# A change to a kernel

A Trainium2 kernel in raw Bass. Each change is traced through the code before it is run; then its result is given, and at the end why.

## The inputs

The reference program's inputs, by name, type and shape:

~~~text
L0_attn_x: float32 [2, 512, 256]
L0_attn_w_qkv: float32 [768, 256]
L0_attn_w_out: float32 [256, 256]
L0_ffn_Wg: float32 [16, 256]
L0_ffn_W1: float32 [16, 176, 256]
L0_ffn_W3: float32 [16, 176, 256]
L0_ffn_W2: float32 [16, 256, 176]
L0_ffn_Ws1: float32 [352, 256]
L0_ffn_Ws3: float32 [352, 256]
L0_ffn_Ws2: float32 [256, 352]
L0_c: float32 [2, 256]
L0_wmod: float32 [256, 1536]
L1_attn_Wq: float32 [256, 256]
L1_attn_bq: float32 [256]
L1_attn_Wk: float32 [16, 256]
L1_attn_bk: float32 [16]
L1_attn_Wv: float32 [16, 256]
L1_attn_bv: float32 [16]
L1_attn_Wo: float32 [256, 256]
L1_attn_bo: float32 [256]
L1_ffn_w12: float32 [8, 256, 256]
L1_ffn_w3: float32 [8, 256, 128]
L1_ffn_router_w: float32 [8, 256]
L1_ffn_expert_bias: float32 [8]
L1_ffn_sw1: float32 [1024, 256]
L1_ffn_sw2: float32 [1024, 256]
L1_ffn_sw3: float32 [256, 1024]
L1_c: float32 [2, 256]
L1_wmod: float32 [256, 1536]
~~~

## The kernel

This version passes the check below. Parts that the changes do not touch are left out, as marked.

~~~python
from contextlib import ExitStack
import numpy as np
import concourse.bass as bass
from concourse import mybir
F32 = mybir.dt.float32
F32R = mybir.dt.float32r
I32 = mybir.dt.int32
ACT = mybir.ActivationFunctionType
ALU = mybir.AluOpType
X = mybir.AxisListType.X
P = 128
B, S, D = 2, 512, 256
KC = D // P
NT = S // P
H, DH = 16, 16
UNITS = B * H
WIN = 64
KEYS0 = P + WIN
# ... lines 19 to 21 left out
VW = 2 * DH
OC = H * VW // P
ROWS = 4 * DH
# ... lines 25 to 31 stand in the diff
QUADS = UNITS // SLOTS
BQ = QUADS // B
WIDTH1 = [2 * P, 2 * P, 3 * P, 4 * P]
BANK1 = [(0, 0), (0, 2 * P), (1, 0), (2, 0)]
# ... lines 36 to 41 stand in the diff
SHT = [-(-n // P) for n in SHARED]
TILES = [SHT[l] + EXPERTS[l] * INTER[l] // P for l in range(2)]
GR = 16
EG = P // GR
HALVES = [n // EG for n in EXPERTS]
TW = 2 * D + D
# ... lines 48 to 54 stand in the diff
    with ctx:
        def sb(name, shape, dt=F32):
            return ctx.enter_context(nc.sbuf_tensor(name, shape, dt))
        def sem(name):
            return ctx.enter_context(nc.semaphore(name))
        PS = ctx.enter_context(nc.psum_tensor("PS", [P, 8, 512], F32))
        q_scr = [nc.dram_tensor(f"q{l}_scr", [UNITS, ROWSM, S], F32, kind="Internal").ap() for l in range(2)]
        k0_scr = nc.dram_tensor("k0_scr", [UNITS, 2, DH, S], F32, kind="Internal").ap()
        k1_scr = nc.dram_tensor("k1_scr", [B, 2, DH, S], F32, kind="Internal").ap()
        x = sb("x", [P, B, NT, D])
        ident = sb("ident", [P, P])
# ... lines 66 to 68 left out
        mask0T = maskR[:, 3 * KEYS0:5 * KEYS0]
        mask1 = maskR[:, 5 * KEYS0:5 * KEYS0 + 2 * P]
        mask1T = maskR[:, 5 * KEYS0 + 2 * P:]
# ... lines 72 to 78 stand in the diff
        modT = sb("modT", [P, 2, 8, B])
        gate = sb("gate", [P, 2, 2, B, D])
        w_raw = sb("w_raw", [P, KC, 3 * D])
        w_flat = w_raw[:, :, :].rearrange("p k n -> p (k n)").rearrange("p (c n) -> p c n", n=D)
        wqkv = [sb(f"wqkv_{n}", [P, KC, 3 * D], F32R) for n in ("hi", "lo")]
        wout = [[sb(f"wout{l}_{n}", [P, OC, D], F32R) for n in ("hi", "lo")] for l in range(2)]
        wq1 = [sb(f"wq1_{n}", [P, KC, D], F32R) for n in ("hi", "lo")]
# ... lines 86 to 97 left out
        nt_ = sb("nt", [P, B, NT])
        nm = sb("nm", [P, B, NT])
# ... lines 100 to 107 stand in the diff
        hR = [sb(f"h_{n}", [P, KC, B, S], F32R) for n in ("hi", "lo")]
        qkR = [sb(f"qk_{n}", [P, 4, S], F32R) for n in ("hi", "lo")]
        q0F = hF[:, :, :, :].rearrange("p k b t -> p (k b) t")
        qF = w_raw[:, :, :].rearrange("p k n -> p (k n)").rearrange("p (m t) -> p m t", t=S)
        qk = [sb(f"qk_slot{s}", [P, 2 * S + WIN], F32R) for s in range(SLOTS)]
# ... lines 113 to 128 stand in the diff
        xnb = [xn[:, :, :], o_parts[:, 0:2, :].rearrange("p a t -> p (a t)").rearrange("p (t d) -> p t d", d=D)]
        ytmp = xn
# ... lines 131 to 141 left out
        csel_raw = pr[1][0:SELK, 3 * KEYS0 + 3 * P:3 * KEYS0 + 5 * P]
        gact = [pr[b][:, 0:S] for b in range(B)]
# ... lines 144 to 150 stand in the diff
        wqkv_high = sem("wqkv_high")
        wqkv_ready = sem("wqkv_ready")
# ... lines 153 to 158 left out
        mod_ps = sem("mod_ps")
        modT_taken = sem("modT_taken")
        gate_taken = sem("gate_taken")
# ... lines 162 to 173 left out
        v_taken = sem("v_taken")
        v1_taken = sem("v1_taken")
        q0F_ready = sem("q0F_ready")
        qF_ready = sem("qF_ready")
# ... lines 178 to 184 stand in the diff
        lg_ps = sem("lg_ps")
        z_ready = sem("z_ready")
# ... lines 187 to 191 left out
        cB_ready = sem("cB_ready")
        out_written = sem("out_written")
# ... lines 194 to 201 stand in the diff
                "w0", "w1", "hi_w", "split", "g", "u", "silu", "gu", "hid", "hi", "lo", "w2",
# ... lines 203 to 208 left out
        def store_maxima(eng, l, b):
            for part, done in ((0, "mhi"), (1, "mlo")):
                eng.wait_ge(at[l][done], b + 1)
                eng.dma_start(q_scr[l][b * H:(b + 1) * H, ROWS + part, :].rearrange("u (t q) -> u t q", q=P),
                              mxT[part][:, b, :].bitcast(F32)).then_inc(at[l][f"mw{b}"], 16)
        @block.sync
        def _(sp):
            def load(name, dst, src):
                sp.dma_start(dst, src).then_inc(loaded[name], 16)
# ... lines 218 to 225 left out
            load("mask", mask_raw, io["mask"])
            load("csel", csel_raw, io["csel"])
# ... lines 228 to 234 stand in the diff
            load("bq", bq[:, :], io["bq"])
            load("bk", bk[:, :], io["bk"])
# ... lines 237 to 239 left out
            for n, (name, w) in enumerate((("wout0", OC), ("wq1", KC), ("wout1", OC))):
                if n:
                    sp.wait_ge(split, n)
                else:
                    sp.wait_ge(wqkv_ready, 1)
                load(name, w_flat[:, 0:w, :], io[name].rearrange("k p n -> p k n"))
            for b in range(B):
                for i, m in enumerate(ORDER0[b]):
                    u = b * H + 8 * (m % 2)
                    for part, done in ((0, qhi), (1, qlo)):
                        sp.wait_ge(done, 4 * b + i + 1)
                        src = qkR[part][:, m, :].bitcast(F32)
                        if m >= 2:
                            sp.dma_start(k0_scr[u:u + 8, part, :, :], src).then_inc(scr0_written[m], 16)
                        else:
# ... lines 255 to 281 stand in the diff
                sp.wait_ge(scr0_written[m], 16 * (4, 2)[m // 2] * B)
            load_attention(0)
            def load_ffn(l, p, s, i):
                if not (isinstance(p, int) and p == 0):
                    sp.wait_ge(ff[l]["split"], 2 * p + s - 1)
# ... lines 287 to 315 left out
            for b in range(B):
                for i in range(2):
                    sp.wait_ge(x_new, 2 * B * 3 + 2 * b + i + 1)
                    rows = slice(b * S + i * S // 2, b * S + (i + 1) * S // 2)
# ... lines 320 to 323 left out
        def _(pool):
            order = [0]
            def then(ins):
                order[0] += 1
                ins.then_inc(pool_order, 1)
                pool.wait_ge(pool_order, order[0])
            for tile in [cparts[:, :, :, :], V1[:, :, :, :], zeroR[:, :].bitcast(F32), k1[:, :, :].bitcast(F32)] \
                    + [t[:, :].bitcast(F32) for t in qk] + [t[:, :, :] for t in Vs]:
                nc.gpsimd.memset(tile, 0.0).then_inc(consts, 1)
            pool.wait_ge(loaded["ident"], 16)
            nc.gpsimd.tensor_copy(identR[:, :], ident[:, :]).then_inc(consts, 1)
            pool.wait_ge(loaded["mask"], 16)
            for to, (start, end) in ((0, (0, 2)), (2, (1, 3)), (4, (2, 5))):
                nc.gpsimd.tensor_copy(maskR[:, to * KEYS0:(to + end - start) * KEYS0],
                                      mask_raw[:, start * KEYS0:end * KEYS0]).then_inc(consts, 1)
            pool.wait_ge(loaded["csel"], 16)
            nc.gpsimd.tensor_copy(cselR[:, :, :].rearrange("p h q -> p (h q)"), csel_raw).then_inc(consts, 1)
            pool.wait_ge(consts, CONSTS - 10)
            for tile in [V1[:, :, :, DH:DH + 1]] + [t[:, :, DH:DH + 1] for t in Vs]:
                nc.gpsimd.memset(tile, 1.0).then_inc(consts, 1)
            for i, rows in enumerate([k1[ROWS:ROWSM, :, :]] + [t[ROWS:ROWSM, S + WIN:] for t in qk]):
                pool.wait_ge(consts, CONSTS - 5 + i)
                nc.gpsimd.memset(rows.bitcast(F32), 1.0).then_inc(consts, 1)
            pool.wait_ge(consts, CONSTS)
            for name, pair, raw in (("wout0", wout[0], w_flat[:, 0:OC, :]), ("wq1", wq1, w_flat[:, 0:KC, :]),
                                    ("wout1", wout[1], w_flat[:, 0:OC, :])):
                pool.wait_ge(loaded[name], 16)
                then(nc.gpsimd.tensor_copy(pair[0][:, :, :], raw))
                nc.gpsimd.tensor_tensor(pair[1][:, :, :], raw, pair[0][:, :, :].bitcast(F32), ALU.subtract)\
                    .then_inc(split, 1)
# ... lines 354 to 387 stand in the diff
                    pool.wait_ge(f[f"w{s}"], 16)
# ... lines 389 to 393 left out
            def early_unit(l, u, b):
                f = ff[l]
                pool.wait_ge(f["hi"], u + 1)
# ... lines 397 to 412 left out
        def _(pe):
            def ge(s, value):
                if not (isinstance(value, int) and value <= 0):
                    pe.wait_ge(s, value)
# ... lines 417 to 424 left out
            def shifts(l, j, bank):
                col = (0, 1, 3, 4)[j // 2] * D + (j % 2) * P
                for k in range(KC):
                    ins = nc.tensor.matmul(PS[:, bank, (l * 8 + j) * B:(l * 8 + j + 1) * B], wmod[l][:, k, col:col + P],
                                           sc[:, l, k, :], start=k == 0, stop=k == KC - 1)
                return ins
            pe.wait_ge(sc_done, 1)
            pe.wait_ge(loaded["wmod0a"], 16)
            for j in range(4):
                ins = shifts(0, j, 7)
            ins.then_inc(mod_ps, 1)
            def shifts_rest0():
                pe.wait_ge(loaded["wmod0b"], 16)
                for j in range(4, 8):
                    ins = shifts(0, j, 7)
                ins.then_inc(mod_ps, 1)
            def shifts1():
                pe.wait_ge(loaded["wmod1"], 16)
                for j in range(8):
                    ins = shifts(1, j, 7)
                ins.then_inc(mod_ps, 1)
            def gates(l):
                pe.wait_ge(scb_done, l + 1)
                if l == 0:
                    pe.wait_ge(loaded["wmod0b"], 16)
                    pe.wait_ge(v_taken, 2 * B)
                for g in range(2):
                    for b in range(B):
                        col = (2, 5)[g] * D
                        for k in range(KC):
                            ins = nc.tensor.matmul(PS[:, GATE_BANK[l] + g, b * D:(b + 1) * D],
                                                   scb[:, k * B + b, :],
                                                   wmod[l][:, k, col:col + D], start=k == 0, stop=k == KC - 1)
                ins.then_inc(mod_ps, 1)
# ... lines 459 to 474 left out
            def project0(b, m):
# ... lines 476 to 482 left out
                bank = BANK0[b][m]
# ... lines 484 to 493 left out
            def project1(b, m):
# ... lines 495 to 502 left out
                bank = BANKS1[b][m]
# ... lines 504 to 516 left out
            def scores(l, g, s, b):
# ... lines 518 to 520 left out
                if l == 0:
                    k = qkR[0][:, bass.ds(2 + (g - BQ * b) // 2, 1), :].rearrange("p m t -> p (m t)")
                    for t in range(NT):
                        bank, col = 2 * (s % 2) + t // 2, (t % 2) * KEYS0
# ... lines 525 to 535 left out
                for qt in range(NT):
                    bank, col = BANK1[qt]
# ... lines 538 to 552 left out
            def maxima_pass(l, beside):
# ... lines 554 to 558 left out
                for b in range(B):
# ... lines 560 to 570 left out
                    with pe.Fori(BQ * b + 1, BQ * (b + 1)) as g:
# ... lines 572 to 583 stand in the diff
                            nc.tensor.matmul(PS[:, bank, 0:2 * KEYS0], identR[:, :], mask0T, start=True, stop=True)
                        ins = nc.tensor.matmul(PS[:, bank, col:col + KEYS0], qk[s][:, S + WIN + kb * P:S + WIN + (kb + 1) * P],
                                               qk[s][:, kb * P:kb * P + KEYS0], start=False, stop=True,
# ... lines 587 to 631 stand in the diff
                    for c in chunks:
                        for i, (a, w) in enumerate(PASSES):
# ... lines 634 to 636 left out
                                                   skip_group_check=not first)
# ... lines 638 to 672 stand in the diff
                project0(0, m)
            maxima_pass(0, ([next0(m) for m in range(4)], [next0(4), [], next0(5), []]))
            values_pass(0)
            def out_projection(l):
                zero(*range(Y_BANK[1], Y_BANK[1] + 2))
                project_out(l, 0, range(OC), True, range(1, NT))
                pe.wait_ge(at[l]["ol"], QUADS - 1)
                project_out(l, 1, range(OC - 1), False)
                pe.wait_ge(at[l]["ol"], QUADS)
                project_out(l, 1, range(OC - 1, OC), False)
            def logits(l):
                E = EXPERTS[l]
# ... lines 685 to 710 left out
            def ffn(l):
# ... lines 712 to 776 left out
                    down(p, 0, 1)
                else:
                    down(p - 1, 1, 1)
            out_projection(0)
            shifts_rest0()
            norm_transposes(1)
            zero(0, 1, 2, 3)
            logits(0)
            ffn(0)
# ... lines 786 to 799 left out
        def _(act):
            def ge(s, value):
                if not (isinstance(value, int) and value <= 0):
                    act.wait_ge(s, value)
            act.wait_ge(loaded["ct"], 16)
            nc.scalar.activation(sc[:, :, :, :], ct[:, :, :, :], ACT.Silu).then_inc(sc_done, 1)
            def gates(l):
                act.wait_ge(mod_ps, (2, 5)[l])
                bank = GATE_BANK[l]
                for g in range(2):
                    nc.scalar.activation(gate[:, l, g, :, :].rearrange("p b d -> p (b d)"), PS[:, bank + g, :],
                                         ACT.Copy, scale=2.0).then_inc(gate_taken, 1)
# ... lines 812 to 872 left out
            act.wait_ge(at[0]["s"], 2 * H)
            def q0_high(ms):
                for m in ms:
                    act.wait_ge(scr0_written[m], 16 * (4, 2)[m // 2])
                    act.wait_ge(q0F_ready, m + 1)
                    nc.scalar.activation(qkR[0][:, m, :], q0F[:, m, :], ACT.Copy).then_inc(qhi, 1)
# ... lines 879 to 881 left out
            take_v(1)
# ... lines 883 to 925 stand in the diff
                    act.wait_ge(cT_ps, 2 * l + b + 1)
                    nc.scalar.activation(cT[:, b, :], PS[0:SELK, 6 + b, :], ACT.Copy).then_inc(cT_ready, 1)
            def take_table(l):
                for i in range(HALVES[l] * B):
                    act.wait_ge(cB_ps, l * HALVES[0] * B + i + 1)
                    nc.scalar.activation(cB[i % B][i // B], PS[:, 6 + i % B, :], ACT.Copy).then_inc(cB_ready, 1)
# ... lines 932 to 1002 left out
            def take_q1(b, m):
                act.wait_ge(proj, 6 * B + 4 * b + m + 1)
                bank = ((0, 1, 2), (7, 6, 7))[b][m]
# ... lines 1006 to 1036 left out
        def _(dve):
            order = [0]
            def then(ins):
                order[0] += 1
                ins.then_inc(dve_order, 1)
                dve.wait_ge(dve_order, order[0])
            def ge(s, value):
                if not (isinstance(value, int) and value <= 0):
                    dve.wait_ge(s, value)
            tt, ts, stt = nc.vector.tensor_tensor, nc.vector.tensor_scalar, nc.vector.scalar_tensor_tensor
# ... lines 1047 to 1060 left out
            def norm(n):
# ... lines 1062 to 1071 left out
                stt(nm[:, :, :], mv[:, :, :, 0], -1.0, r, ALU.mult, ALU.mult).then_inc(rs_ready, 1)
                for t in range(NT):
                    ins = ts(xnb[0][:, t, :], x[:, 0, t, :], mv[:, 0, t, 0:1], rs[:, 0, t:t + 1], ALU.subtract, ALU.mult)
                ins.then_inc(xn_ready[0], 1)
                if n == 0:
                    dve.wait_ge(wqkv_high, 1)
                    tt(wqkv[1][:, :, :], w_raw[:, :, :], wqkv[0][:, :, :].bitcast(F32), ALU.subtract).then_inc(wqkv_ready, 1)
                    first_modulation()
                if n == 1:
                    modulation_rest0()
                if n == 2:
                    modulation1()
                dve.wait_ge(xt_ready, 2 * n + 1)
                for c in range(KC):
                    ts(hF[:, c, 0, :], PS[:, 4 + c, :], modT[:, l, j + 2 + c, 0:1], modT[:, l, j + c, 0:1],
                       ALU.mult, ALU.add).then_inc(h_ready[0], 1)
# ... lines 1088 to 1092 left out
            flatT = modT[:, :, :, :].rearrange("p l j b -> p (l j b)")
            def first_modulation():
                dve.wait_ge(mod_ps, 1)
                then(nc.vector.tensor_copy(flatT[:, 0:4 * B], PS[:, 7, 0:4 * B]))
                scales = modT[:, 0, 2:4, :]
                ts(scales, scales, 1.0, None, ALU.add).then_inc(modT_taken, 1)
                dve.wait_ge(modT_taken, 1)
            def modulation_rest0():
                dve.wait_ge(mod_ps, 3)
                then(nc.vector.tensor_copy(flatT[:, 4 * B:8 * B], PS[:, 7, 4 * B:8 * B]))
                scales = modT[:, 0, 6:8, :]
                ts(scales, scales, 1.0, None, ALU.add).then_inc(modT_taken, 1)
                dve.wait_ge(modT_taken, 2)
            def modulation1():
                dve.wait_ge(shifts1_taken, 1)
                for j in (2, 6):
                    scales = modT[:, 1, j:j + 2, :]
                    ts(scales, scales, 1.0, None, ALU.add).then_inc(modT_taken, 1)
                dve.wait_ge(modT_taken, 4)
# ... lines 1112 to 1120 stand in the diff
            norm(0)
            def maxima(l, g, s):
# ... lines 1123 to 1125 left out
                if l == 0:
                    for i in range(2):
                        ge(a["s"], 2 * u + i + 1)
                        nc.vector.tensor_reduce(nmx[:, bass.ds(NT * u + 2 * i, 2)],
                                                PS[:, 2 * h + i, 0:2 * KEYS0].rearrange("p (t k) -> p t k", k=KEYS0),
                                                X, ALU.max, negate=True).then_inc(a["mxd"], 1)
                    return
                for bank, qt, k, w in ((0, 0, 2, 2 * P), (1, 2, 1, 3 * P), (2, 3, 1, 4 * P)):
                    ge(a["s"], 3 * u + bank + 1)
                    nc.vector.tensor_reduce(nmx[:, bass.ds(NT * u + qt, k)],
                                            PS[:, 3 * h + bank, 0:k * w].rearrange("p (t k) -> p t k", k=w),
                                            X, ALU.max, negate=True).then_inc(a["mxd"], 1)
            def max_low(l, b):
                a = at[l]
# ... lines 1140 to 1159 stand in the diff
            def maxima_rest(l, b):
                with dve.Fori(BQ * b + 1, BQ * (b + 1)) as g:
# ... lines 1162 to 1175 stand in the diff
                    ALU.mult, ALU.subtract).then_inc(qlo, 1)
            maxima_first(0, 0)
            maxima_rest(0, 0)
            for i, m in enumerate(ORDER0[1]):
                dve.wait_ge(qhi, 4 + i + 1)
                tt(qkR[1][:, m, :], q0F[:, m, :], qkR[0][:, m, :].bitcast(F32), ALU.subtract).then_inc(qlo, 1)
            maxima_first(0, 1)
            spread_silu(0)
            max_low(0, 0)
            maxima_rest(0, 1)
            max_low(0, 1)
            gate_steps(0)
            outputs_pass(0)
            def gated(l, which, banks, done, count):
                n = 2 * l + which
                aggregate = None
                for k in range(2 * B):
# ... lines 1193 to 1196 left out
                    tt(tmp, y, gate[:, l, which, b, :].unsqueeze(1).to_broadcast([P, 2, D]), ALU.mult).then_inc(y_gated, 1)
# ... lines 1198 to 1236 left out
            def combine_parts(c, E):
                rows = cparts[:, :, :, :].rearrange("p b t k -> p (b t) k")
                then(nc.vector.tensor_copy(cR[:, :, 0:E], c))
                hi = cR[:, :, 0:E].bitcast(F32)
                nc.vector.tensor_copy(rows[:, :, 0:E], hi)
                tt(rows[:, :, 16:16 + E], c, hi, ALU.subtract).then_inc(cp_ready, 1)
            def router0():
                E, G, T = EXPERTS[0], 4, B * NT
# ... lines 1245 to 1265 left out
            def router1():
                E, T = EXPERTS[1], B * NT
# ... lines 1268 to 1281 left out
            def ffn(l):
# ... lines 1283 to 1294 left out
                def pair(p, kind):
                    for s in range(2):
                        half = (s + SHT[l]) % HALVES[l] if routed(l, kind, s) else None
# ... lines 1298 to 1309 left out
                dve.wait_ge(f["lo"], 2 * TILES[l] - EU)
# ... lines 1311 to 1315 left out
            ffn(0)
# ... lines 1317 to 1323 stand in the diff
                    dve.wait_ge(qhi, 4 * B + 3 * b + m + 1)
                    tt(qkR[1][:, m, :], qF[:, m, :], qkR[0][:, m, :].bitcast(F32), ALU.subtract).then_inc(qlo, 1)
            def take_v1(b):
                dve.wait_ge(proj, 6 * B + 4 * b + 4)
                tt(V1[:, :, b, 0:DH], PS[:, (3, 6)[b], 0:NT * DH].rearrange("p (t d) -> p t d", d=DH),
                   bv[:, :].unsqueeze(1).to_broadcast([P, NT, DH]), ALU.add).then_inc(v1_taken, 1)
# ... lines 1330 to 1345 left out
def shape_tables():
# ... lines 1347 to 1351 left out
    causal = np.where(np.arange(P)[None, :] < q, 0.0, NEG)
    bandT = np.where((c >= q) & (c <= q + WIN), 0.0, NEG)
# ... lines 1354 to 1365 stand in the diff
def by_output_rows(w):
    w = np.pad(w.T.reshape(H, DH, D), ((0, 0), (0, VW - DH), (0, 0)))
# ... lines 1368 to 1376 left out
def kernel(**inputs):
# ... lines 1378 to 1381 left out
    arrays = {
# ... lines 1383 to 1391 left out
        "bq": np.ascontiguousarray(i["L1_attn_bq"].reshape(KC, P).T), "bk": np.tile(i["L1_attn_bk"], P // DH).reshape(P, 1),
# ... lines 1393 to 1401 left out
    io = {k: nc.dram_tensor(f"in_{k}", v.shape, F32, kind="ExternalInput").ap() for k, v in arrays.items()}
# ... lines 1403 to 1406 left out
~~~

## The check

Each version is built for the chip and then run in the instruction-level simulator with its race detector on. The run must end, and the outputs must be finite and agree with the reference within bounds. A version can fail by a data race, a semaphore race, a deadlock, NaN or inf, wrong values, a read of memory that it has not written, or a refusal by the build. The simulator fills memory that was never written with NaN and refuses most reads of bytes that still belong to an earlier tile.

## Change 1, to the kernel above

~~~diff
--- before.py
+++ after.py
@@ -25,7 +25,6 @@
 ROWSM = ROWS + 2
 MAX_BANK = [4, 6]
 Y_BANK = [0, 2]
-DEN = [[(0, S // 2, 7), (S // 2, S, 5)], [(0, S, 7)]]
 LOGIT_BANK = 5
 GATE_BANK = [6, 5]
 SLOTS = 4
@@ -36,6 +35,8 @@
 ORDER1 = [0, 1, 3, 2]
 SPAN1 = sum((NT - kb) * P for kb in range(NT))
 START1 = {kb: sum((NT - j) * P for j in ORDER1[:i]) for i, kb in enumerate(ORDER1)}
+O_BANK = [6, 7]
+SPAN0 = NT * KEYS0
 EXPERTS = [16, 8]
 INTER = [176, 128]
 SHARED = [352, 1024]
@@ -48,7 +49,7 @@
 SELK = 32
 EARLY = 2
 EU = 2 * EARLY
-CONSTS = 27
+CONSTS = 35
 RSQRT_MAGIC = float(0x5F3759DF)
 def build(nc, io, out):
     ctx = ExitStack()
@@ -72,7 +73,6 @@
         headmask = sb("headmask", [P, H])
         zeroR = sb("zeroR", [P, P], F32R)
         tri = sb("tri", [P, 16, 16])
-        esel = sb("esel", [P, P + 1])
         ct = sb("ct", [P, 2, KC, B])
         sc = sb("sc", [P, 2, KC, B])
         wmod = [sb(f"wmod{l}", [P, KC, 6 * D]) for l in range(2)]
@@ -100,8 +100,10 @@
         xn = sb("xn", [P, NT, D])
         hF = sb("hF", [P, KC, B, S])
         scb = hF[:, 0, 0, :].rearrange("p (n q) -> p n q", q=P)
-        gsign = [hF[:, 1, :, :].rearrange("p b t -> p (b t)"),
-                 wmod[0][:, :, :].rearrange("p k n -> p (k n)")[:, 0:2 * B * D]]
+        wmodF = [w[:, :, :].rearrange("p k n -> p (k n)") for w in wmod]
+        w_rawF = w_raw[:, :, :].rearrange("p k n -> p (k n)")
+        hFF = hF[:, :, :, :].rearrange("p k b t -> p (k b t)")
+        gsign = wmodF[0][:, 0:2 * B * D]
         cmpA, cmpB = (w.rearrange("p (t a b) -> p t a b", a=16, b=16)
                       for w in (wmod[0][:, :, :].rearrange("p k n -> p (k n)")[:, 0:B * NT * 16 * 16],
                                 hF[:, :, :, :].rearrange("p k b t -> p (k b t)")))
@@ -113,16 +115,18 @@
         k1 = sb("k1", [P, B, S], F32R)
         qm = [sb(f"q_masked{s}", [P, S], F32R) for s in range(SLOTS)]
         V = sb("V", [P, NT, UNITS, DH])
-        Vs = [sb(f"V_slot{s}", [P, NT, VW]) for s in range(SLOTS)]
+        Vs = [sb(f"V_slot{s}", [P, NT, VW]) for s in range(2 * SLOTS)]
         V1 = sb("V1", [P, NT, B, VW])
         nmx = sb("nmx", [P, UNITS * NT])
         mxT = [sb(f"mxT_{n}", [H * NT, B, P], F32R) for n in ("hi", "lo")]
         pr = [sb(f"pr{s}", [P, SPAN1]) for s in range(2)]
-        probs = [[pr[0], pr[1]] + [w_raw[:, i, :] for i in range(KC)],
-                 [pr[0], pr[1]] + [wmod[1][:, :, :].rearrange("p k n -> p (k n)")[:, i * SPAN1:(i + 1) * SPAN1]
-                                   for i in range(2)]]
+        probs = [[pr[0], pr[1], w_rawF[:, 0:SPAN0], w_rawF[:, SPAN0:], hFF[:, S:S + SPAN0], hFF[:, S + SPAN0:],
+                  wmodF[0][:, 2 * S:2 * S + SPAN0], wmodF[0][:, 2 * S + SPAN0:2 * S + 2 * SPAN0]],
+                 [pr[0], pr[1], wmodF[1][:, 0:SPAN1], wmodF[1][:, SPAN1:2 * SPAN1],
+                  wmodF[0][:, 0:SPAN1], wmodF[0][:, SPAN1:2 * SPAN1], w_rawF[:, 0:SPAN1], hFF[:, 0:SPAN1]]]
         o_parts = sb("o_parts", [P, 3, S])
-        oF, oR, oN = (o_parts[:, i, :] for i in range(3))
+        oF, oN = o_parts[:, 0, :], o_parts[:, 2, :]
+        rden = sb("rden", [P, NT * VW // 8])
         oT = [[w[:, :, :, :].rearrange("p k b t -> p (k b t)").rearrange("p (c t) -> p c t", t=S) for w in hR],
               [w[:, :, :] for w in qkR]]
         mask_raw = pr[1][:, 0:3 * KEYS0 + 3 * P]
@@ -144,7 +148,7 @@
         gu = [pr[b][:, S:2 * S] for b in range(B)]
         hid = [xn[:, 2 * b:2 * b + 2, :].rearrange("p t d -> p (t d)") for b in range(B)]
         hidR = [[qkR[a][:, b, :] for a in range(2)] for b in range(B)]
-        in_names = ["ct", "wmod0a", "wmod0b", "wmod1", "x0", "x1", "wqkv", "ident", "mask", "csel", "tri", "esel", "headmask", "wout0", "wq1",
+        in_names = ["ct", "wmod0a", "wmod0b", "wmod1", "x0", "x1", "wqkv", "ident", "mask", "csel", "tri", "headmask", "wout0", "wq1",
                     "wkv1", "wout1", "wg0", "wg1", "bq", "bk", "bv", "bo", "ebias"]
         loaded = {n: sem(f"ld_{n}") for n in in_names}
         consts = sem("consts")
@@ -178,7 +182,6 @@
         scr0_written = [sem(f"scr0_written{m}") for m in range(4)]
         scr1_written = sem("scr1_written")
         k1_loaded = sem("k1_loaded")
-        o_first = sem("o_first")
         y_ps = sem("y_ps")
         y_gated = sem("y_gated")
         x_new = sem("x_new")
@@ -194,8 +197,8 @@
         at = []
         for l in range(2):
             at.append({n: sem(f"at{l}_{n}") for n in (
-                "qk0", "qk1", "qk2", "qk3", "qm", "s", "mxd", "mt", "mhi", "mlo", "mw0", "mw1", "st", "p", "vs", "o", "oe", "den",
-                "rd", "od", "oh", "ol")})
+                "qk0", "qk1", "qk2", "qk3", "qm", "s", "mxd", "mt", "mhi", "mlo", "mw0", "mw1", "st", "p", "vs", "o", "oe",
+                "rd", "on", "od", "oz", "oh", "ol")})
         ff = []
         for l in range(2):
             ff.append({n: sem(f"ff{l}_{n}") for n in (
@@ -228,7 +231,6 @@
             load("wmod1", wmod[1][:, :, :], io["wmod1"].rearrange("(k p) n -> p k n", p=P))
             load("tri", tri[:, :, :], io["tri"])
             load("headmask", headmask[:, :], io["headmask"])
-            load("esel", esel[:, :], io["esel"])
             for l in range(2):
                 load(f"wg{l}", wg[l][:, :, :], io[f"wg{l}"].rearrange("k p n -> p k n"))
             load("wkv1", wkv1[:, :, :], io["wkv1"].rearrange("k p n -> p k n"))
@@ -255,27 +257,21 @@
                             for row in (2 * part, 2 * part + 1):
                                 sp.dma_start(q_scr[0][u:u + 8, row * DH:(row + 1) * DH, :], src)\
                                     .then_inc(scr0_written[m], 16)
-            def load_keys_major(l, g, s):
-                if not (isinstance(g, int) and g == 0):
-                    sp.wait_ge(at[l]["st"], (1, 2)[l] * (4 * g + s - 3))
-                u = 4 * g + s
-                sp.dma_start(qk[s][0:ROWSM, 0:S].bitcast(F32),
-                             q_scr[l][bass.ds(u, 1), :, :].rearrange("u r t -> (u r) t")).then_inc(at[l][f"qk{s}"], 16)
+            def load_keys_major(l, u):
+                s = u % SLOTS
+                if u >= SLOTS:
+                    sp.wait_ge(at[l]["st"], u - 3)
+                sp.dma_start(qk[s][0:ROWSM, 0:S].bitcast(F32), q_scr[l][u, :, :]).then_inc(at[l][f"qk{s}"], 16)
                 if l == 0:
-                    rows = k0_scr[bass.ds(u, 1), :, :, :].rearrange("u r d t -> (u r d) t")
-                    twice = bass.AP(rows.tensor, rows.offset, [[0, 2]] + list(rows.ap))
-                    sp.dma_start(qk[s][0:ROWS, S + WIN:].bitcast(F32), twice).then_inc(at[l][f"qk{s}"], 16)
+                    rows = k0_scr[u, :, :, :].rearrange("r d t -> (r d) t")
+                    for half in range(2):
+                        sp.dma_start(qk[s][half * ROWS // 2:(half + 1) * ROWS // 2, S + WIN:].bitcast(F32), rows)\
+                            .then_inc(at[l][f"qk{s}"], 16)
             def load_attention(l):
-                sp.wait_ge(at[l]["mw0"], 16 * 2)
-                for s in range(SLOTS):
-                    load_keys_major(l, 0, s)
-                with sp.Fori(1, BQ) as g:
-                    for s in range(SLOTS):
-                        load_keys_major(l, g, s)
-                sp.wait_ge(at[l]["mw1"], 16 * 2)
-                with sp.Fori(BQ, QUADS) as g:
-                    for s in range(SLOTS):
-                        load_keys_major(l, g, s)
+                for b in range(B):
+                    sp.wait_ge(at[l][f"mw{b}"], 16 * 2)
+                    for u in range(b * H, (b + 1) * H):
+                        load_keys_major(l, u)
             store_maxima(sp, 0, 0)
             sp.wait_ge(consts, CONSTS)
             for m in range(4):
@@ -354,34 +350,26 @@
             def ge(s, value):
                 if not (isinstance(value, int) and value <= 0):
                     pool.wait_ge(s, value)
-            def take_values(g, s):
-                u = 4 * g + s
-                ge(at[0]["o"], u - 3)
-                nc.gpsimd.tensor_tensor(Vs[s][:, :, 0:DH], V[:, :, bass.ds(u, 1), :].rearrange("p t u d -> p t (u d)"),
-                                        zeroR[:, 0:NT * DH].bitcast(F32).rearrange("p (t d) -> p t d", d=DH), ALU.add)\
-                    .then_inc(at[0]["vs"], 1)
-            def out_low(l, b, g):
-                ge(at[l]["oh"], g + 1)
-                c = bass.ds(g - BQ * b, 1)
-                nc.gpsimd.tensor_tensor(oT[b][1][:, c, :].rearrange("p c t -> p (c t)"), oN[:, :],
-                                        oT[b][0][:, c, :].rearrange("p c t -> p (c t)").bitcast(F32), ALU.subtract)\
+            def take_values(g):
+                if g >= 2:
+                    pool.wait_ge(at[0]["o"], g - 1)
+                for s in range(SLOTS):
+                    nc.gpsimd.tensor_tensor(Vs[SLOTS * (g % 2) + s][:, :, 0:DH], V[:, :, SLOTS * g + s, :],
+                                            zeroR[:, 0:NT * DH].bitcast(F32).rearrange("p (t d) -> p t d", d=DH), ALU.add)\
+                        .then_inc(at[0]["vs"], 1)
+            def out_low(l, g):
+                pool.wait_ge(at[l]["oh"], g + 1)
+                b, c = g // BQ, g % BQ
+                nc.gpsimd.tensor_tensor(oT[b][1][:, c, :], oN, oT[b][0][:, c, :].bitcast(F32), ALU.subtract)\
                     .then_inc(at[l]["ol"], 1)
             def attention(l):
-                def quad(g, b):
-                    if l == 0:
-                        for s in range(SLOTS):
-                            take_values(g, s)
-                    if b is not None:
-                        out_low(l, b, g - 2)
                 if l == 0:
                     pool.wait_ge(v_taken, 2 * B)
-                    quad(0, None)
-                    quad(1, None)
-                for b, (start, end) in enumerate(((2, BQ + 2), (BQ + 2, QUADS))):
-                    with pool.Fori(start, end) as g:
-                        quad(g, b)
-                out_low(l, B - 1, QUADS - 2)
-                out_low(l, B - 1, QUADS - 1)
+                    take_values(0)
+                for g in range(QUADS):
+                    if l == 0 and g + 1 < QUADS:
+                        take_values(g + 1)
+                    out_low(l, g)
             def weights_low(l, i, s):
                 f = ff[l]
                 if isinstance(i, int) and i < 2:
@@ -572,12 +560,13 @@
                         for s in range(SLOTS):
                             scores(l, g, s, b)
                 max_rows(l, 1)
-            def keys_major(l, g, s, b):
+            def keys_major(l, u):
                 a = at[l]
-                u = 4 * g + s
-                ge(a[f"qk{s}"], (32, 16)[l] * (g + 1))
+                s, b = u % SLOTS, u // H
+                pe.wait_ge(a[f"qk{s}"], (48, 16)[l] * (u // SLOTS + 1))
+                if u >= 2:
+                    pe.wait_ge(a["p"], u - 1)
                 if l == 0:
-                    ge(a["p"], u - 1)
                     for kb in range(NT):
                         bank, col = 2 * (s % 2) + kb // 2, (kb % 2) * KEYS0
                         if kb % 2 == 0:
@@ -587,45 +576,35 @@
                                                skip_group_check=True)
                     ins.then_inc(a["st"], 1)
                     return
-                for i, kb in enumerate(ORDER1):
-                    if i < 2:
-                        ge(a["p"], 2 * (u - 2) + i + 1)
+                for kb in ORDER1:
                     n = (NT - kb) * P
                     bank, col = 3 * (s % 2) + START1[kb] // S, START1[kb] % S
                     nc.tensor.matmul(PS[:, bank, col:col + n], k1[:, b, kb * P:(kb + 1) * P], qk[s][:, kb * P:S],
                                      start=True, stop=True)
                     ins = nc.tensor.matmul(PS[:, bank, col:col + P], identR[:, :], mask1T, start=False, stop=True,
                                            skip_group_check=True)
-                    if i in (0, NT - 1):
-                        ins.then_inc(a["st"], 1)
-            def values(l, g, h, b):
+                ins.then_inc(a["st"], 1)
+            def values(l, g):
                 a = at[l]
-                u = 4 * g + 2 * h
-                if h == 0:
-                    ge(a["oe"], g)
+                if g >= 2:
+                    pe.wait_ge(a["oe"], g - 1)
                 if l == 0:
-                    ge(a["vs"], u + 2)
-                ge(a["p"], (l + 1) * (u + 2))
+                    pe.wait_ge(a["vs"], SLOTS * (g + 1))
+                pe.wait_ge(a["p"], SLOTS * (g + 1))
                 for kb in range(NT):
-                    for s in (2 * h, 2 * h + 1):
+                    for s in range(SLOTS):
+                        slot = SLOTS * (g % 2) + s
                         if l == 0:
                             col, n = kb * KEYS0, min(KEYS0, S - kb * P)
-                            v = Vs[s][:, kb, :]
+                            v = Vs[slot][:, kb, :]
                         else:
                             col, n = START1[kb], S - kb * P
-                            v = V1[:, kb, b, :]
-                        ins = nc.tensor.matmul(PS[s * VW:(s + 1) * VW, 6, kb * P:kb * P + n], v, probs[l][s][:, col:col + n],
+                            v = V1[:, kb, g // BQ, :]
+                        ins = nc.tensor.matmul(PS[s * VW:(s + 1) * VW, O_BANK[g % 2], kb * P:kb * P + n], v,
+                                               probs[l][slot][:, col:col + n],
                                                start=kb == 0, stop=kb == NT - 1, skip_group_check=True,
                                                tile_position=(0, s * VW))
-                        if kb == NT - 1:
-                            ins.then_inc(a["o"], 1)
-            def denominators(l, g):
-                a = at[l]
-                ge(a["od"], g)
-                ge(a["oe"], g + 1)
-                for lo, hi, bank in DEN[l]:
-                    nc.tensor.matmul(PS[:, bank, 0:hi - lo], esel[:, 0:P], oF[:, lo:hi], start=True, stop=True)\
-                        .then_inc(a["den"], 1)
+                ins.then_inc(a["o"], 1)
             def project_out(l, b, chunks, first, tiles=range(NT)):
                 for t in tiles:
                     dst = PS[:, Y_BANK[b] + t // 2, (t % 2) * D:(t % 2 + 1) * D]
@@ -638,35 +617,25 @@
                     if t % 2 and chunks[-1] == OC - 1:
                         ins.then_inc(y_ps, 1)
             def values_pass(l):
-                def second(g, b):
-                    for h in range(2):
-                        for s in (2 * h, 2 * h + 1):
-                            if s < SLOTS - 2:
-                                keys_major(l, g, s + 2, b)
-                            elif isinstance(g, int) and g == BQ - 1:
-                                keys_major(l, g + 1, s + 2 - SLOTS, 1)
-                            elif not (isinstance(g, int) and g == QUADS - 1):
-                                keys_major(l, g + 1, s + 2 - SLOTS, b)
-                        if h == 0 and not (isinstance(g, int) and g == 0):
-                            denominators(l, g - 1)
-                        if l == 0 and isinstance(g, int) and g == 0 and h == 0:
-                            pe.wait_ge(gate_taken, 2)
-                        values(l, g, h, b)
                 for s in range(2):
-                    keys_major(l, 0, s, 0)
+                    keys_major(l, s)
                 if l == 0:
                     gates(0)
                 pe.wait_ge(at[l]["mlo"], B)
-                second(0, 0)
-                with pe.Fori(1, BQ - 1) as g:
-                    second(g, 0)
-                second(BQ - 1, 0)
-                with pe.Fori(BQ, QUADS - 1) as g:
-                    second(g, 1)
-                second(QUADS - 1, 1)
+                if l == 0:
+                    pe.wait_ge(gate_taken, 2)
+                for s in range(2, SLOTS):
+                    keys_major(l, s)
+                for g in range(1, QUADS):
+                    keys_major(l, SLOTS * g)
+                    keys_major(l, SLOTS * g + 1)
+                    values(l, g - 1)
+                    keys_major(l, SLOTS * g + 2)
+                    keys_major(l, SLOTS * g + 3)
+                values(l, QUADS - 1)
                 pe.wait_ge(split, (1, 3)[l])
+                pe.wait_ge(at[l]["ol"], BQ)
                 project_out(l, 0, range(OC), True, (0,))
-                denominators(l, QUADS - 1)
             def next0(*ms):
                 return [lambda m=m: project0(1, m) for m in ms]
             for m in range(6):
@@ -883,43 +852,27 @@
             max_high(0, 0)
             mask_rest(0, 1)
             max_high(0, 1)
-            def exponentials(l, g, s):
+            def exponentials(l, u):
                 a = at[l]
-                u = 4 * g + s
-                h = s % 2
-                ge(a["o"], u + 1 - SLOTS)
+                g, h, slot = u // SLOTS, u % 2, u % (2 * SLOTS)
+                if g >= 2 and u % SLOTS == 0:
+                    act.wait_ge(a["o"], g - 1)
+                act.wait_ge(a["st"], u + 1)
                 if l == 0:
-                    ge(a["st"], u + 1)
                     nc.scalar.activation(
-                        probs[l][s][:, 0:NT * KEYS0].rearrange("p (a k) -> p a k", k=2 * KEYS0),
+                        probs[l][slot][:, 0:SPAN0].rearrange("p (a k) -> p a k", k=2 * KEYS0),
                         PS[:, 2 * h:2 * h + 2, 0:2 * KEYS0], ACT.Exp)\
                         .then_inc(a["p"], 1)
                     return
                 flat = PS[:, 3 * h:3 * h + 3, :].rearrange("p a q -> p (a q)")
-                for i, (lo, hi) in enumerate(((0, S), (S, SPAN1))):
-                    ge(a["st"], 2 * u + i + 1)
-                    nc.scalar.activation(probs[l][s][:, lo:hi], flat[:, lo:hi], ACT.Exp).then_inc(a["p"], 1)
-            def out_high(l, b, g):
-                ge(at[l]["od"], g + 1)
-                nc.scalar.activation(oT[b][0][:, bass.ds(g - BQ * b, 1), :].rearrange("p c t -> p (c t)"), oN[:, :],
-                                     ACT.Copy).then_inc(at[l]["oh"], 1)
+                nc.scalar.activation(probs[l][slot][:, 0:SPAN1], flat[:, 0:SPAN1], ACT.Exp).then_inc(a["p"], 1)
             def attention(l):
-                def quad(g, b):
-                    for s in range(SLOTS):
-                        exponentials(l, g, s)
-                        if l == 0 and isinstance(g, int) and g == 0 and s == 1:
-                            gates(0)
-                        if s == 0 and b is not None:
-                            out_high(l, b, g - 2)
                 if l == 0:
                     act.wait_ge(split, 3)
-                quad(0, None)
-                quad(1, None)
-                for b, (start, end) in enumerate(((2, BQ + 2), (BQ + 2, QUADS))):
-                    with act.Fori(start, end) as g:
-                        quad(g, b)
-                out_high(l, B - 1, QUADS - 2)
-                out_high(l, B - 1, QUADS - 1)
+                for u in range(UNITS):
+                    exponentials(l, u)
+                    if l == 0 and u == 1:
+                        gates(0)
             attention(0)
             def take_rows(l):
                 for b in range(B):
@@ -1112,9 +1065,9 @@
             def gate_steps(l):
                 g = gate[:, l, :, :, :].rearrange("p g b d -> p (g b d)")
                 dve.wait_ge(gate_taken, 2 * (l + 1))
-                then(ts(gsign[l], g, 0.0, 0.5, ALU.is_ge, ALU.subtract))
+                then(ts(gsign, g, 0.0, 0.5, ALU.is_ge, ALU.subtract))
                 then(stt(g, g, -1.0, g, ALU.mult, ALU.max))
-                then(stt(g, g, 0.5, gsign[l], ALU.max, ALU.mult))
+                then(stt(g, g, 0.5, gsign, ALU.max, ALU.mult))
             for b in range(B):
                 dve.wait_ge(loaded[f"x{b}"], 16)
                 statistics(b, range(NT))(b + 1)
@@ -1140,20 +1093,24 @@
                 dve.wait_ge(a["mhi"], b + 1)
                 tt(mxT[1][:, b, :], PS[0:H * NT, MAX_BANK[l], 0:P], mxT[0][:, b, :].bitcast(F32), ALU.subtract)\
                     .then_inc(a["mlo"], 1)
-            def take_outputs(l, g):
+            def outputs(l, g):
                 a = at[l]
-                ge(a["od"], g)
-                ge(a["o"], 4 * g + 4)
-                nc.vector.tensor_copy(oF[:, l:], PS[:, 6, l:]).then_inc(a["oe"], 1)
-            def divide(l, g):
-                a = at[l]
-                n = len(DEN[l])
-                for i, (lo, hi, bank) in enumerate(DEN[l]):
-                    ge(a["den"], n * g + i + 1)
-                    nc.vector.reciprocal(oR[:, lo:hi], PS[:, bank, 0:hi - lo]).then_inc(a["rd"], 1)
-                ge(a["rd"], n * (g + 1))
+                blocks = oF.rearrange("p (j c) -> p j c", c=VW)
+                dve.wait_ge(a["o"], g + 1)
+                nc.vector.transpose(oF, PS[:, O_BANK[g % 2], :]).then_inc(a["oe"], 1)
+                dve.wait_ge(a["oe"], g + 1)
+                nc.vector.reciprocal(rden[:, :], blocks[:, :, DH]).then_inc(a["rd"], 1)
+                dve.wait_ge(a["rd"], g + 1)
+                tt(blocks[:, :, 0:DH], blocks[:, :, 0:DH], rden[:, :].unsqueeze(2).to_broadcast([P, NT * VW // 8, DH]),
+                   ALU.mult).then_inc(a["on"], 1)
+                dve.wait_ge(a["on"], g + 1)
                 ge(a["ol"], g)
-                tt(oN[:, :], oF[:, :], oR[:, :], ALU.mult).then_inc(a["od"], 1)
+                nc.vector.transpose(oN, oF).then_inc(a["od"], 1)
+                dve.wait_ge(a["od"], g + 1)
+                if l:
+                    nc.vector.memset(oN[:, 0:1], 0.0).then_inc(a["oz"], 1)
+                    dve.wait_ge(a["oz"], g + 1)
+                nc.vector.tensor_copy(oT[g // BQ][0][:, g % BQ, :], oN).then_inc(a["oh"], 1)
             def maxima_first(l, b):
                 for s in range(SLOTS):
                     maxima(l, BQ * b, s)
@@ -1162,14 +1119,8 @@
                     for s in range(SLOTS):
                         maxima(l, g, s)
             def outputs_pass(l):
-                if l:
-                    nc.vector.tensor_copy(oF[:, 0:1], esel[:, P:]).then_inc(o_first, 1)
-                    dve.wait_ge(o_first, 1)
-                take_outputs(l, 0)
-                divide(l, 0)
-                with dve.Fori(1, QUADS) as g:
-                    take_outputs(l, g)
-                    divide(l, g)
+                for g in range(QUADS):
+                    outputs(l, g)
             for m in range(4):
                 dve.wait_ge(qhi, m + 1)
                 stt(qkR[1][:, m, :], PS[:, m, :], SCALE if m < 2 else 1.0, qkR[0][:, m, :].bitcast(F32),
@@ -1317,7 +1268,6 @@
             norm(2)
             gate_steps(1)
             dve.wait_ge(loaded["bv"], 16)
-            dve.wait_ge(loaded["esel"], 16)
             dve.wait_ge(consts, CONSTS)
             def q1_low(b):
                 for m in range(3):
@@ -1354,12 +1304,10 @@
     mask = np.concatenate([first, later, bandT, causal, np.full((P, P), NEG), causal.T], 1).astype(np.float32)
     headmask = (q // DH == np.arange(H)[None, :] % (P // DH)).astype(np.float32)
     tri = np.broadcast_to(np.tril(np.ones((16, 16)), -1), (P, 16, 16)).astype(np.float32)
-    denominator = (q % VW == DH).astype(np.float32)
-    esel = np.concatenate([denominator * (q // VW == np.arange(P)[None, :] // VW), denominator], 1).astype(np.float32)
     k = np.arange(SELK)[:, None, None]
     expert = np.arange(2)[None, :, None] * EG + np.arange(P)[None, None, :] // GR
     csel = ((k == expert) | (k == 16 + expert)).astype(np.float32).reshape(SELK, 2 * P)
-    return {"ident": np.eye(P, dtype=np.float32), "mask": mask, "tri": np.ascontiguousarray(tri), "esel": esel,
+    return {"ident": np.eye(P, dtype=np.float32), "mask": mask, "tri": np.ascontiguousarray(tri),
             "headmask": headmask, "csel": csel}
 def chunked_T(w):
     return np.ascontiguousarray(w.T.reshape(KC, P, w.shape[0]))
~~~

### Trace

1. The diff, in order.
   - Constants: `DEN` goes, `O_BANK = [6, 7]` and `SPAN0` arrive, and `CONSTS` goes 27 to 35.
   - SBUF: `esel` goes, `rden` arrives, `gsign` becomes `wmodF[0][:, 0:2 * B * D]`, `Vs` goes from 4 to 8 tiles, and `probs` goes to 8 slots per layer over `w_raw`, `hF` and `wmod`.
   - Semaphores: `o_first` and `den` go; `on` and `oz` arrive.
   - SP: key loads are unrolled, with three DMAs per unit in layer 0.
   - Pool: `take_values(g)` and `out_low(l, g)` are unrolled.
   - PE: `keys_major`, `values` and `values_pass` work by quad, with outputs in banks 6 and 7.
   - ACT: `exponentials(l, u)`, and no `out_high`.
   - DVE: `outputs` transposes, divides and transposes back, and writes `oT` hi.
   - Tables: `esel` goes.

2. `CONSTS` against what counts it. Every printed increment of `consts` is on Pool. In the passing code the first loop covers `cparts`, `V1`, `zeroR`, `k1` (4), `qk` (4) and `Vs` (4), which is 12. `identR` makes 13, the three `maskR` copies 16, and `cselR` 17. Then `pool.wait_ge(consts, CONSTS - 10)` asks for 27 - 10 = 17, which is met. The 1.0 memsets over `[V1] + Vs` add 5, giving 22 = `CONSTS - 5`. The `k1` and `qk` rows add 5, giving 27. The old count is fully accounted for by these lines, so no other engine contributes.

3. The same run with eight `Vs`. The first loop gives 4 + 4 + 8 = 16. `identR` gives 17, the masks 20, and `cselR` 21. The 1.0 memsets would add 9, giving 30, and the rows 5, giving 35. The total 35 agrees with the new `CONSTS`, and `CONSTS - 5 + i` at i = 0 is 30, which also agrees.

4. Does the middle wait agree too? `pool.wait_ge(consts, CONSTS - 10)` lies in a printed line that no hunk touches. It now asks for 35 - 10 = 25. Before it, Pool has issued 21 increments. The next increments come from `for tile in [V1[:, :, :, DH:DH + 1]] + [t[:, :, DH:DH + 1] for t in Vs]`, which sits behind this wait on the same queue. The 10 was 5 + 5; with nine ones-memsets the distance is 9 + 5 = 14. The counter stops at 21 and the wait for 25 is never met.

5. Could another engine supply the missing four? Step 2 shows that all 27 old increments are Pool's, and no hunk adds a `then_inc(consts, ...)`. The other uses are waits: among them, SP has `sp.wait_ge(consts, CONSTS)` before the attention loads, and DVE has `dve.wait_ge(consts, CONSTS)`. Pool therefore never reaches the `wout0` split, `split` stays 0, SP stalls on `sp.wait_ge(split, n)` at n = 1, and ACT would stall on `act.wait_ge(split, 3)`. This is a hang on every schedule.

6. `probs[0]` slots 6 and 7, at `wmodF[0]` elements 1024 to 1792 and 1792 to 2560. Is `wmod[0]` dead by then? PE calls `shifts_rest0()` after `out_projection(0)`, reading columns 768 to 1280 of each k. Flat, that is 768..1280 and 2304..2816. Slot 6 covers 1024..1280 and slot 7 covers 2304..2560, and `gsign` (0..1024) covers 768..1024, written by `gate_steps(0)` earlier. Those weights would be overwritten in an ordered way, through `p` and `ol`, so layer 0's second modulation would be finite and wrong. This is a second fault, met only if the run got past step 4.

7. Other `probs` storage. `w_rawF` is 1536 wide, which is 2 x 768, and `split` 3 guards it. `hFF[:, S:]` holds 512..2048 and avoids `scb` at 0..512; the `q0F` readers are ordered by the `scr0_written` waits before `load_attention(0)`. These close.

8. SP loads. Layer 0 adds 16 for the query rows and 16 for each of two key halves, 48 per use, and PE waits `48 * (u // SLOTS + 1)`. The reload of a slot at u waits `st` at u - 3, which is the count after unit u - 4. At u = 4 that is 1, and at u = 31 it is 28. These close.

9. PE and ACT. `keys_major` at u = 2 waits `p` 1, which frees the score banks of unit 0. `values(l, g)` waits `p` 4(g + 1), and `oe` g - 1 from g = 2, so bank 6 is emptied before quad 2 writes it. ACT at quad 2 waits `o` 1, which frees slots 0 to 3. PE's `gates(0)` in banks 6 and 7 is closed by `pe.wait_ge(gate_taken, 2)`; ACT reaches its `gates(0)` after units 0 and 1, whose scores PE has already issued. No cycle appears here.

10. DVE `outputs`. A transpose of fp32 [128, 512] works in 32 by 32 blocks, as the Trainium skill's page on VectorE's perf modes describes, and 32 equals `VW`, so element DH of each of the 16 blocks is the denominator. `rden` is 4 * 32 / 8 = 16 wide, which matches. Each dependent instruction has its own wait (`oe`, `rd`, `on`, `od`, `oz`). `oN` is guarded by `ge(a["ol"], g)`. Layer 1's column 0 is zeroed before the copy to `oT`; `NEG` is in a line left out, so its earlier finiteness is not settled.

11. Weighing. The build has no evident reason to refuse: the engines only read and write memories they may access, and removing `esel` balances most of the added `Vs` space. The stale offset in `CONSTS - 10` strikes in Pool's opening code, on any schedule, before attention begins. The overwritten `wmod[0]` would give wrong values but lies far behind it. The forecast is a deadlock, with Pool waiting for 25 while `consts` holds 21.

Verdict before the run: it deadlocks (chance of passing: 2 in 100).

### Result

The version deadlocked.

~~~text
DeadlockException: Deadlock detected!
simulate(): machine quiescent with 29 timeline(s) still parked — deadlock:
  core 0 I-3400: parked on SemWait { wait: SyncWait { sync_type: semaphore, id: 146, ant_name: Some("proj"), wait_mode: sem_ge_imm, wait_value: Some(7), wait_reg: None }, receive_overhead_ns: 8 }
  core 0 I-441: parked on SemWait { wait: SyncWait { sync_type: semaphore, id: 123, ant_name: Some("consts"), wait_mode: sem_ge_imm, wait_value: Some(25), wait_reg: None }, receive_overhead_ns: 35 }
  core 0 I-4473: parked on SemWait { wait: SyncWait { sync_type: semaphore, id: 176, ant_name: Some("at0_s"), wait_mode: sem_ge_imm, wait_value: Some(1), wait_reg: None }, receive_overhead_ns: 7 }
[cut]
~~~

## Trying a fix

Step 4 found this: I-441 is Pool's `pool.wait_ge(consts, CONSTS - 10)`, asking for 25 while `consts` holds 21. With nine ones-memsets and five row memsets still behind it, the offset must be 14. Step 6's overwritten `wmod[0]` columns, including those under `gsign`, need mending too.

~~~diff
--- before.py
+++ after.py
@@ -104,5 +104,5 @@
         w_rawF = w_raw[:, :, :].rearrange("p k n -> p (k n)")
         hFF = hF[:, :, :, :].rearrange("p k b t -> p (k b t)")
-        gsign = wmodF[0][:, 0:2 * B * D]
+        gsign = xn[:, :, :].rearrange("p t d -> p (t d)")
         cmpA, cmpB = (w.rearrange("p (t a b) -> p t a b", a=16, b=16)
                       for w in (wmod[0][:, :, :].rearrange("p k n -> p (k n)")[:, 0:B * NT * 16 * 16],
@@ -122,5 +122,5 @@
         pr = [sb(f"pr{s}", [P, SPAN1]) for s in range(2)]
         probs = [[pr[0], pr[1], w_rawF[:, 0:SPAN0], w_rawF[:, SPAN0:], hFF[:, S:S + SPAN0], hFF[:, S + SPAN0:],
-                  wmodF[0][:, 2 * S:2 * S + SPAN0], wmodF[0][:, 2 * S + SPAN0:2 * S + 2 * SPAN0]],
+                  wmodF[0][:, 0:SPAN0], wmodF[0][:, 5 * D:5 * D + SPAN0]],
                  [pr[0], pr[1], wmodF[1][:, 0:SPAN1], wmodF[1][:, SPAN1:2 * SPAN1],
                   wmodF[0][:, 0:SPAN1], wmodF[0][:, SPAN1:2 * SPAN1], w_rawF[:, 0:SPAN1], hFF[:, 0:SPAN1]]]
@@ -335,5 +335,5 @@
             pool.wait_ge(loaded["csel"], 16)
             nc.gpsimd.tensor_copy(cselR[:, :, :].rearrange("p h q -> p (h q)"), csel_raw).then_inc(consts, 1)
-            pool.wait_ge(consts, CONSTS - 10)
+            pool.wait_ge(consts, CONSTS - 14)
             for tile in [V1[:, :, :, DH:DH + 1]] + [t[:, :, DH:DH + 1] for t in Vs]:
                 nc.gpsimd.memset(tile, 1.0).then_inc(consts, 1)
~~~

The wait now asks for 21, which Pool reaches. Layer 0 slots 6 and 7 take `wmod[0]` elements 0..768 and 1280..2048, clear of 768..1280 and 2304..2816. `gsign` takes `xn`, 1024 wide, whose transposes DVE has awaited through `xt_ready`. Risks are a left-out use of `xn`, layer 1's larger aliases of `w_raw` and `hF`, and non-finite values in query 0 before the memset. A pass is somewhat likelier than not. Chance of passing: 69 in 100.

The patched version passed the check.

The run confirms that the patched version completes with outputs within bounds; it was not run on a chip. Raising the offset to 14 cures the deadlock and adds no order. Moving `gsign` and layer 0's slots 6 and 7 keeps eight `probs` slots and gives up no printed part of the change, but no run tested those two hunks alone. That nothing else uses `xn` meanwhile rests partly on left-out lines.

## Why change 1 failed

The deciding rule is arithmetic in the code: a wait must not exceed the increments that can precede it. Before the change that line asked for 27 - 10 = 17, exactly what Pool had then issued. A chip would hang too, since the Trainium skill's page on debugging hangs lists unsatisfiable semaphore waits as a cause.

Step 6's fault follows another rule: storage may be reused only after its last reader, and ordering the overwrite before that reader does not help. Before the change layer 0 kept `gsign` in `hF` and its probabilities outside `wmod[0]`, which left those weights intact.

The trace in hindsight. The forecast of a deadlock was right, and step 4 decided it.

Step 11 is false at "removing `esel` balances most of the added `Vs` space": `esel` frees 129 x 4 = 516 bytes per partition, while four `Vs` tiles add 4 x 512 = 2048 and `rden` 64, so about a quarter is balanced. The version did build.

Step 6's second fault is real in the code, but no run reached it. The patched version lacks it: layer 0's slots now cover 0..768 and 1280..2048 of `wmod[0]`, and `gsign` lies in `xn`, so columns 768 to 1280 of each k stay whole for `shifts_rest0()`.

Step 5 is false at "ACT would stall on `act.wait_ge(split, 3)`": the message has a wait for `at0_s` 1 unmet, and ACT's `act.wait_ge(at[0]["s"], 2 * H)` stands before that line, so ACT stops at it or earlier. Step 10's doubt about `NEG` rests on a left-out line; the patched version's outputs were finite in the simulator.

To carry over. When a change adds tiles to a list whose memsets increment a shared counter, recount every wait written as a constant minus an offset, because the increments behind that wait can grow as well as the total.
